# Prepare phase: the first three conv3 tiles of the next image group, and their copies into T2, moved into the tail of the current group's step

A Trainium2 kernel in raw Bass, reviewed for correctness before it was run.

## The reference

~~~python
import numpy as np
import jax
import jax.numpy as jnp
def _softmax(x, axis=-1):
    return jax.nn.softmax(x, axis=axis)
def _gelu(x):
    return jax.nn.gelu(x, approximate=True)
def _silu(x):
    return jax.nn.silu(x)
def _sigmoid(x):
    return jax.nn.sigmoid(x)
def _layernorm(x, axis=-1, eps=1e-05):
    m = jnp.mean(x, axis=axis, keepdims=True)
    v = jnp.var(x, axis=axis, keepdims=True)
    return (x - m) / jnp.sqrt(v + eps)
def _scatter_add(tgt, idx, src, axis=0):
    return tgt.at[idx].add(src)
def _segment_sum(src, seg, n):
    return jax.ops.segment_sum(src, seg, n)
kernel_name = 'mk_conv_attn_hybrid_d2_conv_nchw128_r4_6133c3'
def setup_inputs(seed: int=0):
    np.random.seed(seed)
    _w = jnp.asarray
    def _rec_inputs():
        import jax
        import jax.numpy as jnp
        _gk = jax.random.key(seed)
        x = -0.0002023 + 1 * jax.random.normal(jax.random.fold_in(_gk, 1), (16, 32, 56, 56), jnp.float32)
        return x
    x = _rec_inputs()
    def _L0_conv_setup():
        import math
        import jax, jax.numpy as jnp
        import numpy as np
        from jax import lax
        N, C, H, W = (16, 32, 56, 56)
        def _conv(x, w, padding, dilation=(1, 1), groups=1):
            return lax.conv_general_dilated(x, w, window_strides=(1, 1), padding=[(padding[0], padding[0]), (padding[1], padding[1])], rhs_dilation=dilation, dimension_numbers=('NCHW', 'OIHW', 'NCHW'), feature_group_count=groups)
        key = jax.random.key(seed)
        ks = jax.random.split(key, 6)
        x = jax.random.normal(ks[0], (N, C, H, W), jnp.float32)
        w2 = jax.random.normal(ks[1], (C, C, 1, 3), jnp.float32) * 0.05
        p6w = jax.random.normal(ks[2], (1, C, 7, 1), jnp.float32) * 0.02
        w7 = jax.random.normal(ks[3], (C, 1, 1, 5), jnp.float32) * 0.05
        w8 = jax.random.normal(ks[4], (C, 1, 5, 5), jnp.float32) * 0.05
        p9w = jax.random.normal(ks[5], (1, 1, 7, C), jnp.float32) * 0.02
        return {'x': x, 'w2': w2, 'p6w': p6w, 'w7': w7, 'w8': w8, 'p9w': p9w}
    _L0_conv_all = _L0_conv_setup()
    _L0_conv_in = {k: v for k, v in _L0_conv_all.items() if k in ('w2', 'p6w', 'w7', 'w8', 'p9w')}
    del _L0_conv_all
    def _L1_attn_setup():
        import jax, jax.numpy as jnp
        import numpy as np
        B, S, D = (4, 1024, 32)
        key = jax.random.key(seed)
        ks = jax.random.split(key, 4)
        scale = 1.0 / np.sqrt(D)
        return {'x': jax.random.normal(ks[0], (B, S, D), dtype=jnp.float32), 'Wq': jax.random.normal(ks[1], (D, D), dtype=jnp.float32) * scale, 'bq': jnp.zeros((D,), dtype=jnp.float32), 'Wk': jax.random.normal(ks[2], (D, D), dtype=jnp.float32) * scale, 'bk': jnp.zeros((D,), dtype=jnp.float32), 'Wv': jax.random.normal(ks[3], (D, D), dtype=jnp.float32) * scale, 'bv': jnp.zeros((D,), dtype=jnp.float32)}
    _L1_attn_all = _L1_attn_setup()
    _L1_attn_in = {k: v for k, v in _L1_attn_all.items() if k in ('Wq', 'bq', 'Wk', 'bk', 'Wv', 'bv')}
    del _L1_attn_all
    def _L1_ffn_setup():
        import jax, jax.numpy as jnp
        import numpy as np
        B, N, D, C, E, K = (8, 2048, 32, 32, 8, 2)
        key = jax.random.key(seed)
        k0, k1, k2 = jax.random.split(key, 3)
        x = jax.random.normal(k0, (B, N, D), dtype=jnp.float32)
        router_w = jax.random.normal(k1, (D, E), dtype=jnp.float32) * 0.05
        router_b = jnp.zeros((E,), dtype=jnp.float32)
        expert_w = jax.random.normal(k2, (E, D, C), dtype=jnp.float32) * (1.0 / np.sqrt(D))
        expert_b = jnp.zeros((E, C), dtype=jnp.float32)
        return {'x': x, 'router_w': router_w, 'router_b': router_b, 'expert_w': expert_w, 'expert_b': expert_b}
    _L1_ffn_all = _L1_ffn_setup()
    _L1_ffn_in = {k: v for k, v in _L1_ffn_all.items() if k in ('router_w', 'router_b', 'expert_w', 'expert_b')}
    del _L1_ffn_all
    return {'x': x, 'L0_conv_w2': _L0_conv_in['w2'], 'L0_conv_p6w': _L0_conv_in['p6w'], 'L0_conv_w7': _L0_conv_in['w7'], 'L0_conv_w8': _L0_conv_in['w8'], 'L0_conv_p9w': _L0_conv_in['p9w'], 'L1_attn_Wq': _L1_attn_in['Wq'], 'L1_attn_bq': _L1_attn_in['bq'], 'L1_attn_Wk': _L1_attn_in['Wk'], 'L1_attn_bk': _L1_attn_in['bk'], 'L1_attn_Wv': _L1_attn_in['Wv'], 'L1_attn_bv': _L1_attn_in['bv'], 'L1_ffn_router_w': _L1_ffn_in['router_w'], 'L1_ffn_router_b': _L1_ffn_in['router_b'], 'L1_ffn_expert_w': _L1_ffn_in['expert_w'], 'L1_ffn_expert_b': _L1_ffn_in['expert_b']}
def reference(x, L0_conv_w2, L0_conv_p6w, L0_conv_w7, L0_conv_w8, L0_conv_p9w, L1_attn_Wq, L1_attn_bq, L1_attn_Wk, L1_attn_bk, L1_attn_Wv, L1_attn_bv, L1_ffn_router_w, L1_ffn_router_b, L1_ffn_expert_w, L1_ffn_expert_b):
    import jax
    import jax.numpy as jnp
    def _L0_conv_ref(x, w2, p6w, w7, w8, p9w):
        import math
        import jax, jax.numpy as jnp
        import numpy as np
        from jax import lax
        N, C, H, W = (16, 32, 56, 56)
        def _conv(x, w, padding, dilation=(1, 1), groups=1):
            return lax.conv_general_dilated(x, w, window_strides=(1, 1), padding=[(padding[0], padding[0]), (padding[1], padding[1])], rhs_dilation=dilation, dimension_numbers=('NCHW', 'OIHW', 'NCHW'), feature_group_count=groups)
        n, c, h, w = x.shape
        xp = jnp.pad(x, ((0, 0), (0, 0), (0, 0), (6, 6)))
        t1 = jnp.stack([xp[..., 2 * k:2 * k + w] for k in range(7)], axis=2)
        t2 = _conv(x, w2, (0, 1))
        t3 = jnp.einsum('nakhw,nbhw->nakb', t1, x) / math.sqrt(h * w)
        t2p = jnp.pad(t2, ((0, 0), (0, 0), (3, 3), (0, 0)))
        t4 = jnp.stack([t2p[:, :, k:k + h, :] for k in range(7)], axis=2)
        t6 = p6w * t3
        t7 = _conv(t2, w7, (0, 2), groups=c)
        t8 = _conv(x, w8, (4, 4), dilation=(2, 2), groups=c)
        t9 = p9w * t6
        t10 = jnp.einsum('nakb,nakhw->nbhw', t9, t4) / math.sqrt(c * 7)
        t11 = t10 - t7
        t12 = t8 - t11
        return t12
    def _L1_attn_ref(x, Wq, bq, Wk, bk, Wv, bv):
        import jax, jax.numpy as jnp
        import numpy as np
        B, S, D = (4, 1024, 32)
        q = jnp.einsum('bsd,de->bse', x, Wq) + bq
        k = jnp.einsum('bsd,de->bse', x, Wk) + bk
        v = jnp.einsum('bsd,de->bse', x, Wv) + bv
        d = x.shape[-1]
        scores = jnp.einsum('bqd,bkd->bqk', q, k) / jnp.sqrt(jnp.asarray(d, x.dtype))
        attn = jax.nn.softmax(scores, axis=-1)
        out = jnp.einsum('bqk,bkd->bqd', attn, v)
        return out + x
    def _L1_ffn_ref(x, router_w, router_b, expert_w, expert_b):
        import jax, jax.numpy as jnp
        import numpy as np
        B, N, D, C, E, K = (8, 2048, 32, 32, 8, 2)
        router_probs = jax.nn.softmax(x @ router_w + router_b, axis=-1)
        top_p, top_i = jax.lax.top_k(router_probs, K)
        top_p = top_p / jnp.sum(top_p, axis=-1, keepdims=True)
        expert_out = jnp.einsum('bnd,edc->bnec', x, expert_w) + expert_b
        gathered = jnp.take_along_axis(expert_out, top_i[..., None], axis=2)
        return jnp.einsum('bnk,bnkc->bnc', top_p, gathered)
    def _gn(v, G=32, eps=1e-05):
        B_, C_, H_, W_ = v.shape
        g = v.reshape(B_, G, C_ // G, H_, W_)
        m = jnp.mean(g, axis=(2, 3, 4), keepdims=True)
        s = jnp.var(g, axis=(2, 3, 4), keepdims=True)
        return ((g - m) / jnp.sqrt(s + eps)).reshape(v.shape)
    def _ln_c(v, eps=1e-06):
        m = jnp.mean(v, axis=1, keepdims=True)
        s = jnp.var(v, axis=1, keepdims=True)
        return (v - m) / jnp.sqrt(s + eps)
    def _ln_t(v, eps=1e-05):
        m = jnp.mean(v, axis=-1, keepdims=True)
        s = jnp.var(v, axis=-1, keepdims=True)
        return (v - m) / jnp.sqrt(s + eps)
    def _to_tokens(v):
        B_, C_, H_, W_ = v.shape
        return v.reshape(B_, C_, H_ * W_).transpose(0, 2, 1)
    def _from_tokens(t, like):
        B_, C_, H_, W_ = like.shape
        return t.transpose(0, 2, 1).reshape(B_, C_, H_, W_)
    x = x + _L0_conv_ref(_gn(x), L0_conv_w2, L0_conv_p6w, L0_conv_w7, L0_conv_w8, L0_conv_p9w)
    t = _to_tokens(x)
    t = t + _L1_attn_ref(_ln_t(t), L1_attn_Wq, L1_attn_bq, L1_attn_Wk, L1_attn_bk, L1_attn_Wv, L1_attn_bv)
    t = t + _L1_ffn_ref(_ln_t(t), L1_ffn_router_w, L1_ffn_router_b, L1_ffn_expert_w, L1_ffn_expert_b)
    x = _from_tokens(t, x)
    return x
_drawn_inputs = setup_inputs
def setup_inputs(seed=0):
    import zlib
    import numpy as np
    out = dict(_drawn_inputs(seed))
    spreads = {'L1_attn_bq': (0.0, 0.28),
     'L1_attn_bk': (0.0, 0.8),
     'L1_attn_bv': (0.0, 0.1),
     'L1_ffn_router_b': (0.0, 0.1),
     'L1_ffn_expert_b': (0.0, 0.1)}
    factors = {'L0_conv_p6w': 7.461, 'L0_conv_p9w': 8.0}
    for name, (base, spread) in spreads.items():
        noise = np.random.default_rng([zlib.crc32(name.encode()), seed]).standard_normal(out[name].shape)
        drawn = base * np.exp(spread * noise) if base else spread * noise
        out[name] = jnp.asarray(drawn.astype(out[name].dtype))
    for name, factor in factors.items():
        out[name] = (out[name] * factor).astype(out[name].dtype)
    return out
~~~

## The kernel before

This version passed the check below.

Parts that the change does not touch are left out, as marked.

~~~python
import math
from contextlib import ExitStack
from typing import NamedTuple
import numpy as np
import concourse.bass as bass
from concourse import mybir
F32 = mybir.dt.float32
F16 = mybir.dt.float16
ALU = mybir.AluOpType
ACT = mybir.ActivationFunctionType
AX = mybir.AxisListType
N, C, H, W = 16, 32, 56, 56
P = 128
G = P // C
NG = N // G
T = H * W
TILE = 448
NT = T // TILE
TR = TILE // W
NC = -(-T // P)
LAST = T - (NC - 1) * P
NP = NC // 2
JC = NP + 1
TQ = JC * P
E = 8
GN_EPS, LN_EPS = 1e-5, 1e-5
XW, XTOP, XLEFT = W + 6, 4, 6
XLEN = (H + 2 * XTOP) * XW + 12
XS_LEN = XLEN - 2 * (G - 1)
YW, YTOP, YLEFT = W + 4, 3, 2
YLEN = (H + 2 * YTOP) * YW + 8
YS_LEN = (H + YTOP) * YW + 4
GR = 2 * XW
# ... lines 34 to 84 left out
def build_program(nc, x, wts, out):
    def scratch(name, shape, dt):
        return nc.dram_tensor(name, shape, dt, kind="Internal").ap()
# ... lines 88 to 101 left out
WZ = E * C + E
FI_LOADS = 3 + 6 * G
AT_B = 3
def finish_tensors(nc, ctx):
    def sb(name, shape, dt=F32):
        return ctx.enter_context(nc.sbuf_tensor("fi_" + name, shape, dt))
    def sem(name):
        return ctx.enter_context(nc.semaphore("fi_" + name))
# ... lines 110 to 118 left out
def prepare(nc, x, wts, scr):
    with ExitStack() as ctx:
        def sb(name, shape, dt=F32):
            return ctx.enter_context(nc.sbuf_tensor("sb_" + name, shape, dt))
        def ps(name, shape, dt=F32):
            return ctx.enter_context(nc.psum_tensor(name, shape, dt))
        def sem(name):
            return ctx.enter_context(nc.semaphore(name))
# ... lines 127 to 147 left out
        TT = sb("TT", [P, 2, 4 * G, P])
        stacks = sb("stacks", [P, G * XS_LEN])
        XS = stacks[:].rearrange("p (n l) -> p n l", n=G)
        stacks2 = sb("stacks2", [P, G * YS_LEN])
        T2S = stacks2[:].rearrange("p (n l) -> p n l", n=G)
        XI = TT[:].rearrange("p a q s -> p (a q s)")[:, 0:T]
        YS_CUT = 23 * YW
        TM = stacks2[:, YS_CUT:YS_CUT + 2 * NC * C].rearrange("p (n k c) -> p n k c", n=2, k=NC)
# ... lines 156 to 160 left out
        TK, XH = sb("TK", [P, 2, NC, C]), sb("XH", [P, 2 * JC * C])
# ... lines 162 to 164 left out
        XH_LEN = 2 * JC * C
# ... lines 166 to 183 left out
        names = ("w_in w_zero w_dve w_pe x_in xi_used t2_zero xp_ready stat_var stat_std conv3_full conv5_full "
                 "q_full t2_ready t_full t_free gram_done lhs10_ready x1_ready tok_out tk_in tm_cen tm_sq tm_var "
                 "tm_std taps_done gram_out gram_sum xh_ready y_high res_ready res_out val_ready val_out y16_ready k_full ks_ready ks_out u_hi "
                 "u_ready us_out order")
        (w_in, w_zero, w_dve, w_pe, x_in, xi_used, t2_zero, xp_ready, stat_var, stat_std, conv3_full, conv5_full,
         q_full, t2_ready, t_full, t_free, gram_done, lhs10_ready, x1_ready, tok_out, tk_in, tm_cen, tm_sq,
         tm_var, tm_std, taps_done, gram_out, gram_sum, xh_ready, y_high, res_ready, res_out, val_ready, val_out, y16_ready, k_full, ks_ready, ks_out,
         u_hi, u_ready, us_out, order) = map(sem, names.split())
# ... lines 192 to 197 left out
        NW = 14
        KSETS, QSETS, QTILE = 2, 4, TQ // 4
        TSETS = G * NT + NT
        HALVES = (range(0, 3), range(3, NT))
        XS_CUT = 32 * XW
        STRIPS = 16 * G * G
        HG = G // 2
        STRIP_ORDER = [p for k in range(G) for j in range(HG) for p in ((j, (HG + j + k) % G), (HG + j, (j + k) % G))]
# ... lines 206 to 209 left out
            return G * len(HALVES[0]) * h + n * len(HALVES[h]) + k - HALVES[h][0]
        def xrows(ap, row, col, rows=TR):
            a = row * XW + col
            return ap[..., a:a + rows * XW].rearrange("p (r w) -> p r w", w=XW)[:, :, 0:W]
        def yrows(ap, row, col, rows=TR):
            a = row * YW + col
            return ap[..., a:a + rows * YW].rearrange("p (r w) -> p r w", w=YW)[:, :, 0:W]
        @block.sync
        def _(sp):
            def load(g):
                sp.dma_start(XI, x_g[bass.ds(g, 1)].rearrange("a p t -> (a p) t")).then_inc(x_in, 16)
            load(0)
            for dst, name in ((ident, "ident"), (ident16, "ident16"), (eye4, "eye4"), (w8s, "w8s"), (w8e, "w8e"),
                              (w7e, "w7e")):
                sp.dma_start(dst[:], wts[name]).then_inc(w_in, 16)
            sp.dma_start(p6[:], wts["p6"]).then_inc(w_in, 16)
            sp.dma_start(p9[:].rearrange("p a c -> p (a c)"), wts["p9"]).then_inc(w_in, 16)
            sp.wait_ge(w_zero, 1)
            sp.dma_start(lhs2[0:C, 0, :], wts["w2t"][0]).then_inc(w_in, 16)
            sp.dma_start(lhs2[C:2 * C, 0, :], wts["w2t"][2]).then_inc(w_in, 16)
            sp.dma_start(lhs2[0:C, 1, :], wts["w2t"][1]).then_inc(w_in, 16)
            sp.dma_start(wqk[1:C, :, :], wts["wqk"][1:C, :].rearrange("p (a c) -> p a c", a=2)).then_inc(w_in, 16)
            sp.dma_start(wqk[0:1, :, :], wts["bqk"].rearrange("p (a c) -> p a c", a=2)).then_inc(w_in, 16)
            sp.dma_start(wqk0[1:C, :, :], wts["wqk"][0:1, :].broadcast_to([C - 1, 2 * C]).rearrange(
                "p (a c) -> p a c", a=2)).then_inc(w_in, 16)
            def fill_stacks(g, h):
                a, z = (0, XS_CUT) if h == 0 else (XS_CUT, XS_LEN)
                for n, s in STRIP_ORDER:
                    sp.dma_start(XS[C * s:C * s + C, n, a:z],
                                 Xp[C * n:C * n + C, 2 * s + a:2 * s + z]).then_inc(xs_in[h], 16)
            def fill_stacks2(g, h):
                a, z = (0, YS_CUT) if h == 0 else (YS_CUT, YS_LEN)
                sp.wait_ge(t2_ready, g * NT + (3 if h == 0 else NT))
                for n, s in STRIP_ORDER:
                    sp.dma_start(T2S[C * s:C * s + C, n, a:z],
                                 T2[C * n:C * n + C, YW * s + a:YW * s + z]).then_inc(t2s_in[h], 16)
            def store_keys(m, n, z):
                r = m * G + n
                sp.wait_ge(ks_ready, (r + 1) * KSETS)
                sp.dma_start(image("ks", r), z.KS).then_inc(ks_out, 16)
            def store_queries(m, n, z):
                r = m * G + n
                sp.wait_ge(u_ready, (r + 1) * QSETS)
                sp.dma_start(image("us", r), z.US).then_inc(us_out, 16)
            def store_stacks(m, n, z):
                store_keys(m, n, z)
                store_queries(m, n, z)
            def step(g, new, old, more):
                m = g - 1
                if old and not new:
                    for n in range(G):
                        store_stacks(m, n, own[n])
                    return
                if old:
                    sp.wait_ge(conv5_full, g * NT)
                    fill_stacks(g, 1)
                    fill_stacks2(g, 0)
                    store_stacks(m, 0, first[0])
                    sp.wait_ge(tok_out, m * 16 + 16)
                else:
                    sp.wait_ge(xp_ready, 1)
                    fill_stacks(0, 0)
                    fill_stacks(0, 1)
                    fill_stacks2(0, 0)
                fill_stacks2(g, 1)
                if old:
                    store_keys(m, 1, first[1])
                if more:
                    sp.wait_ge(gram_done, (g + 1) * 2 * G)
                    load(g + 1)
                if old:
                    store_queries(m, 1, first[1])
                    store_stacks(m, 2, first[2])
                if more:
                    sp.wait_ge(xp_ready, g + 2)
                    sp.wait_ge(conv5_full, g * NT + 4)
                    fill_stacks(g + 1, 0)
                if old:
                    store_stacks(m, 3, first[3])
            steps(step)
            for done in (res_out, val_out, ks_out, us_out):
                sp.wait_ge(done, N * 16)
        @block.tensor
        def _(pe):
            def conv3(g, i):
                if i in (0, 3):
                    pe.wait_ge(xs_in[i // 3], (g + 1) * STRIPS)
                if i >= 2:
                    pe.wait_ge(t2_ready, g * NT + i - 1)
                for j in range(2):
                    for n in range(G):
                        last = nc.tensor.matmul(psA[C * n:C * n + C, i % 2, 0:TILE], lhs2[:, j, :],
                                                xrows(XS[:, n], XTOP + TR * i, XLEFT - 1 + j),
                                                start=(j == 0), stop=(j == 1))
                last.then_inc(conv3_full, 1)
            def turn_stack(g, n, h):
                for k in HALVES[h]:
                    u = turned_set(n, h, k)
                    if u >= 2:
                        pe.wait_ge(t_free, g * TSETS + u - 1)
                    for q in range(G):
                        a = (XTOP + 2 * (G * k + q)) * XW
                        last = nc.tensor.transpose(psT[0:GR, u % 2, q * P:(q + 1) * P], XS[:, n, a:a + GR], ident[:])
                    last.then_inc(t_full, 1)
            def correlate(g, n, h):
                place = (h * G + n) % 2
                pe.wait_ge(t_free, g * TSETS + turned_set(n, h, HALVES[h][-1]) + 1)
                for i in range(G * len(HALVES[h])):
                    q = i % G
                    last = nc.tensor.matmul(psG[C * q:C * q + C, n * P:(n + 1) * P], TT[0:GR, place, i, 0:C],
                                            TT[0:GR, place, i, :], start=(h == 0 and n == 0 and i < G),
                                            stop=(h == 1 and n == G - 1 and i >= G * (len(HALVES[h]) - 1)))
                    if i == G * len(HALVES[h]) - 1:
                        last.then_inc(gram_done, 1)
            def conv5(g, i, taps=range(7), beside=()):
                if i >= 2 and taps[0] == 0:
                    pe.wait_ge(x1_ready, g * NT + i - 1)
                for j in taps:
                    if j == 5 and i in (0, 2):
                        pe.wait_ge(t2s_in[i // 2], (g + 1) * STRIPS)
                    for n in range(G):
                        o = psA[C * n:C * n + C, (NT + i) % 2, 0:TILE]
                        if j < 5:
                            w, v = lhs8[:, j, :], xrows(XS[:, n], TR * i + 2 * j, 2)
                        else:
                            w, v = lhs10[:, j - 5, n, :], yrows(T2S[:, n], TR * i + YTOP * (6 - j), YLEFT)
                        last = nc.tensor.matmul(o, w, v, start=(j == 0), stop=(j == 6))
                    if j == 6:
                        last.then_inc(conv5_full, 1)
                    if j - taps[0] < len(beside):
                        part, *args = beside[j - taps[0]]
                        part(*args)
            def mix(g):
                for i in range(2):
                    pe.wait_ge(gram_out, g * 2 + i + 1)
                    nc.tensor.matmul(psT[:, i], adder[:], (gsb, gT)[i][:], start=True, stop=True).then_inc(gram_sum, 1)
            def turn_output(g):
                pe.wait_ge(x1_ready, g * NT + NT)
                for k in range(NT):
                    u = G * NT + k
                    pe.wait_ge(t_free, g * TSETS + u - 1)
                    for q in range(min(G, NC - G * k)):
                        a = (G * k + q) * P
                        last = nc.tensor.transpose(psT[:, u % 2, q * P:(q + 1) * P], X1[:, a:a + P], ident[:])
                    last.then_inc(t_full, 1)
            def turn_keys(m, n, s, z):
                r = m * G + n
                if s == 0:
                    pe.wait_ge(y16_ready, r + 1)
                if r >= 1:
                    pe.wait_ge(u_ready, r * QSETS - 2 + s)
                o = psQ[:, s % 3].bitcast(F16)
                for q in range(min(8, JC - 8 * s)):
                    j = 8 * s + q
                    last = nc.tensor.transpose(o[:, q * P:(q + 1) * P], z.Y16[:, j * P:(j + 1) * P], ident16[:])
                last.then_inc(k_full, 1)
            def queries(m, n, i, z):
                r = m * G + n
                if i == 0:
                    pe.wait_ge(ks_ready, (r + 1) * KSETS)
                    if r >= 1:
                        pe.wait_ge(u_ready, r * QSETS)
                elif i == 3:
                    pe.wait_ge(u_ready, r * QSETS + 1)
                o, k = psQ[:, (KSETS + i) % 3, 0:QTILE], z.KS[:, i * QTILE:(i + 1) * QTILE]
                nc.tensor.matmul(o, mhi[:], k, start=True, stop=False)
                nc.tensor.matmul(o, mlo[:], k, start=False, stop=True).then_inc(q_full, 1)
            def step(g, new, old, more):
                m = g - 1
                def keys_of(n):
                    return [(turn_keys, m, n, s, first[n]) for s in range(KSETS)] if old else []
                def queries_of(n):
                    return [(queries, m, n, i, first[n]) for i in range(QSETS)] if old else []
                def run(parts):
                    for part, *args in parts:
                        part(*args)
                if not new:
                    for n in range(G):
                        for s in range(KSETS):
                            turn_keys(m, n, s, own[n])
                        for i in range(QSETS):
                            queries(m, n, i, own[n])
                    return
                for i in range(3):
                    conv3(g, i)
                turn_stack(g, 0, 0)
                turn_stack(g, 1, 0)
                correlate(g, 0, 0)
                turn_stack(g, 2, 0)
                correlate(g, 1, 0)
                turn_stack(g, 3, 0)
                correlate(g, 2, 0)
                run(keys_of(0))
                correlate(g, 3, 0)
                for i in range(3, NT):
                    conv3(g, i)
                    run(queries_of(0)[i - 3:i - 2])
                turn_stack(g, 0, 1)
                turn_stack(g, 1, 1)
                correlate(g, 0, 1)
                turn_stack(g, 2, 1)
                correlate(g, 1, 1)
                run(keys_of(1))
                turn_stack(g, 3, 1)
                correlate(g, 2, 1)
                run(queries_of(1)[0:2])
                correlate(g, 3, 1)
                run(queries_of(1)[2:4])
                pe.wait_ge(t2_ready, g * NT + NT)
                conv5(g, 0, range(0, 2))
                mix(g)
                conv5(g, 0, range(2, 5))
                conv5(g, 1, range(0, 5))
                pe.wait_ge(lhs10_ready, g + 1)
                for i in range(2):
                    conv5(g, i, range(5, 7))
                between = {2: keys_of(2), 3: queries_of(2)}
                for i in range(2, NT - 1):
                    conv5(g, i, beside=between.get(i, ()))
                conv5(g, NT - 1, range(0, 4))
                conv5(g, NT - 1, range(4, 7), keys_of(3))
                run(queries_of(3))
                turn_output(g)
            pe.wait_ge(w_dve, 1)
            nc.tensor.matmul(psG[:, 0:P], wqkT4[:, 0], wqkT4[:, 1], start=True, stop=True).then_inc(w_pe, 1)
            pe.wait_ge(w_dve, 2)
            steps(step)
        @block.scalar
        def _(act):
            def to_t2(g, i):
                if i == 0:
                    act.wait_ge(t2_zero, 1)
                    if g > 0:
                        act.wait_ge(taps_done, g)
                        for h in range(2):
                            act.wait_ge(t2s_in[h], g * STRIPS)
                act.wait_ge(conv3_full, g * NT + i + 1)
                nc.scalar.activation(yrows(T2[:], YTOP + TR * i, YLEFT),
                                     psA[:, i % 2, 0:TILE].rearrange("p (r w) -> p r w", w=W),
                                     ACT.Copy).then_inc(t2_ready, 1)
            def turned(g, n, h, part=slice(None)):
                place = (h * G + n) % 2
                if h * G + n >= 2:
                    act.wait_ge(gram_done, g * 2 * G + h * G + n - 1)
                else:
                    act.wait_ge(xi_used, g + 1)
                for k in HALVES[h][part]:
                    u = turned_set(n, h, k)
                    a = G * (k - HALVES[h][0])
                    act.wait_ge(t_full, g * TSETS + u + 1)
                    nc.scalar.activation(TT[0:GR, place, a:a + G, :], psT[0:GR, u % 2].rearrange("p (q s) -> p q s", q=G),
                                         ACT.Copy).then_inc(t_free, 1)
            def squares(m, n, z):
                if n >= 1 and z is first[n]:
                    act.wait_ge(ks_out, m * G * 16 + n * 16)
                act.wait_ge(tm_cen, m * G + n + 1)
                nc.scalar.activation(z.SQ, z.XH, ACT.Square).then_inc(tm_sq, 1)
            def deviations(m, n):
                act.wait_ge(tm_var, m * G + n + 1)
                nc.scalar.activation(lrs[:], lvar[:], ACT.Sqrt).then_inc(tm_std, 1)
            def high_parts(m, n, z):
                r = m * G + n
                if r >= 1 and z is first[n]:
                    act.wait_ge(k_full, r * KSETS)
                act.wait_ge(xh_ready, r + 1)
                nc.scalar.activation(z.Y[:, :, :, 0, :], z.XR, ACT.Copy).then_inc(y_high, 1)
            def keys(m, n, z):
                for s in range(KSETS):
                    a = 8 * s * P
                    w = min(8 * P, TQ - a)
                    act.wait_ge(k_full, (m * G + n) * KSETS + s + 1)
                    nc.scalar.activation(z.KS[:, a:a + w], psQ[:, s % 3].bitcast(F16)[:, 0:w], ACT.Copy).then_inc(ks_ready, 1)
            def query_high(m, n, tiles, z):
                if n >= 1 and z is first[n]:
                    act.wait_ge(us_out, m * G * 16 + n * 16)
                for i in tiles:
                    act.wait_ge(q_full, (m * G + n) * QSETS + i + 1)
                    nc.scalar.activation(z.US[:, i * QTILE:(i + 1) * QTILE], psQ[:, (KSETS + i) % 3, 0:QTILE],
                                         ACT.Copy).then_inc(u_hi, 1)
            def step(g, new, old, more):
                m = g - 1
                if old and not new:
                    def images(part, *ns):
                        for n in ns:
                            part(m, n, own[n])
                    def root(n):
                        deviations(m, n)
                    def queries_high(n):
                        query_high(m, n, range(QSETS), own[n])
                    images(squares, 0, 1)
                    root(0)
                    images(high_parts, 0)
                    images(squares, 2)
                    root(1)
                    images(keys, 0)
                    images(high_parts, 1)
                    images(squares, 3)
                    root(2)
                    queries_high(0)
                    images(high_parts, 2)
                    images(keys, 1)
                    root(3)
                    queries_high(1)
                    images(high_parts, 3)
                    images(keys, 2)
                    queries_high(2)
                    images(keys, 3)
                    queries_high(3)
                    return
                if old:
                    act.wait_ge(t_free, g * TSETS)
                    act.dma_start(tok_g[bass.ds(m, 1), :, 2:G].rearrange("a p n f -> (a p) n f"),
                                  TM.rearrange("p n k c -> p n (k c)")).then_inc(tok_out, 16)
                for i in range(3):
                    to_t2(g, i)
                if old:
                    squares(m, 0, first[0])
                turned(g, 0, 0)
                if old:
                    deviations(m, 0)
                turned(g, 1, 0)
                if old:
                    high_parts(m, 0, first[0])
                turned(g, 2, 0)
                turned(g, 3, 0)
                if old:
                    keys(m, 0, first[0])
                for i in range(3, NT):
                    to_t2(g, i)
                    if old:
                        query_high(m, 0, (i - 3,), first[0])
                turned(g, 0, 1, slice(0, 2))
                if old:
                    squares(m, 1, first[1])
                turned(g, 0, 1, slice(2, None))
                turned(g, 1, 1, slice(0, 2))
                if old:
                    deviations(m, 1)
                turned(g, 1, 1, slice(2, None))
                if old:
                    high_parts(m, 1, first[1])
                turned(g, 2, 1)
                if old:
                    keys(m, 1, first[1])
                turned(g, 3, 1)
                if old:
                    query_high(m, 1, range(QSETS), first[1])
                    squares(m, 2, first[2])
                    deviations(m, 2)
                    high_parts(m, 2, first[2])
                if more:
                    act.wait_ge(stat_var, g + 2)
                    nc.scalar.activation(rs[:], var[:], ACT.Sqrt).then_inc(stat_std, 1)
                if old:
                    keys(m, 2, first[2])
                    query_high(m, 2, range(QSETS), first[2])
                    squares(m, 3, first[3])
                    deviations(m, 3)
                    high_parts(m, 3, first[3])
                    keys(m, 3, first[3])
                    query_high(m, 3, range(QSETS), first[3])
                    act.wait_ge(res_out, m * G * 16 + G * 16)
                act.wait_ge(conv5_full, g * NT + NT)
                for k in range(NT):
                    u = G * NT + k
                    q = min(G, NC - G * k)
                    act.wait_ge(t_full, g * TSETS + u + 1)
                    v = psT[:, u % 2, 0:q * P].rearrange("p (q n c) -> p n q c", n=G, c=C)
                    nc.scalar.activation(TK[:, :, G * k:G * k + q, :], v[:, 0:2], ACT.Copy)
                    nc.scalar.activation(TM[:, :, G * k:G * k + q, :], v[:, 2:G], ACT.Copy).then_inc(t_free, 1)
                if old:
                    act.wait_ge(ks_out, m * G * 16 + G * 16)
                    act.wait_ge(us_out, m * G * 16 + G * 16)
            act.wait_ge(stat_var, 1)
            nc.scalar.activation(rs[:], var[:], ACT.Sqrt).then_inc(stat_std, 1)
            steps(step)
        @block.gpsimd
        def _(pool):
            def store_tokens(m, n, z, more):
                r = m * G + n
                pool.wait_ge(res_ready, r + 1)
                pool.dma_start(image("res", r), z.TK.rearrange("p k c -> p (k c)")).then_inc(res_out, 16)
                pool.wait_ge(val_ready, r + 1)
                pool.dma_start(image("val", r), z.XH.rearrange("p k c -> p (k c)")).then_inc(val_out, 16)
                if n < 2 and more:
                    if n == 0:
                        pool.wait_ge(tok_out, m * 16 + 16)
                    pool.wait_ge(res_out, m * G * 16 + (n + 1) * 16)
                    pool.dma_start(TK[:, n].rearrange("p k c -> p (k c)"), image("tokens", r + 2)).then_inc(tk_in, 16)
            def step(g, new, old, more):
                if old:
                    for n in range(G):
                        pool.wait_ge(xh_ready, (g - 1) * G + n + 1)
                        z = first[n] if new else own[n]
                        nc.gpsimd.tensor_tensor(z.TK, z.TK, z.XH, ALU.add).then_inc(res_ready, 1)
                        store_tokens(g - 1, n, z, new)
            steps(step)
        @block.vector
        def _(dve):
            added = [0]
            done = [0]
            base = [0]
            def mark(ins):
                done[0] += 1
                return ins.then_inc(order, 1)
            def settled():
                dve.wait_ge(order, base[0] + done[0])
            def link(ins):
                mark(ins)
                settled()
            nc.vector.memset(lhs2[:], 0.0)
            nc.vector.memset(wqk[:], 0.0)
            nc.vector.memset(wqk0[:], 0.0).then_inc(w_zero, 1)
            nc.vector.memset(Xp[:], 0.0)
            nc.vector.memset(T2[:], 0.0).then_inc(t2_zero, 1)
            nc.vector.memset(X1[:, T:NC * P], 0.0)
            nc.vector.memset(lhs10[:], 0.0).then_inc(w_zero, 1)
            dve.wait_ge(w_zero, 2)
            dve.wait_ge(w_in, 16 * NW)
            for s in range(G):
                nc.vector.tensor_copy(adder[:, C * s:C * s + C], eye4[:])
            for i in range(5):
                nc.vector.tensor_scalar(lhs8[:, i, :], eye4[:], w8s[:, i:i + 1], None, ALU.mult)
            nc.vector.tensor_scalar(w7d[:], eye4[0:C], w7e[0:C, 2:3], None, ALU.mult)
            for i in range(2):
                link(nc.vector.tensor_scalar(p69[:, i, :], p9[:, i, :], p6[:, i:i + 1],
                                             -1.0 / math.sqrt(H * W * C * 7), ALU.mult, ALU.mult))
            link(nc.vector.tensor_tensor(wqk[:], wqk[:], wqk0[:], ALU.subtract))
            for i in range(2):
                link(nc.vector.transpose(wqkT[:, i, :], wqk[:, i, :]))
            for i in range(2):
                for s in range(G):
                    last = nc.vector.tensor_copy(wqkT4[:, i, s, :], wqkT[:, i, :])
            last.then_inc(w_dve, 1)
            dve.wait_ge(w_pe, 1)
            link(nc.vector.tensor_scalar(mfull[:], psG[:, 0:P], 1.0 / math.sqrt(C), None, ALU.mult))
            link(nc.vector.tensor_copy(mhi[:], mfull[:]))
            link(nc.vector.tensor_tensor(mlo[:], mfull[:], mhi[:], ALU.subtract))
            for w in (mhi, mlo):
                for h in range(2):
                    for q in range(2):
                        a = (2 * q + 1 - h) * C
                        link(nc.vector.memset(w[P // 2 * h:P // 2 * h + P // 2, a:a + C], 0.0))
                    link(nc.vector.memset(w[P // 2 * h + C:P // 2 * h + C + 1, :], 0.0))
            link(nc.vector.memset(XH[:, NC * C:], 0.0))
            nc.vector.memset(tmp1[:], 0.0).then_inc(w_dve, 1)
            x3 = X1[:, 0:T].rearrange("p (r w) -> p r w", w=W)
            xi3 = XI.rearrange("p (r w) -> p r w", w=W)
            def sample(g, tiles):
# ... lines 659 to 679 left out
            def centre(m, n, z):
                lsum = lsums[n % 2]
                if n < 2 or z is not first[n]:
                    dve.wait_ge(t_free, m * TSETS + TSETS)
                else:
# ... lines 685 to 712 left out
            def taps_row(rows):
                dve.wait_ge(x1_ready, added[0])
                for i in rows:
                    last = nc.vector.scalar_tensor_tensor(out=x3, in0=yrows(T2[:], YTOP, i, H), scalar=w7e[:, i:i + 1],
# ... lines 717 to 726 left out
            def new_weights(g):
# ... lines 728 to 737 left out
                nc.vector.tensor_tensor(lhs10[0:C, 0], lhs10[0:C, 0], w7d[:].unsqueeze(1).broadcast_to([C, G, C]),
                                        ALU.add).then_inc(lhs10_ready, 1)
            def step(g, new, old, more):
                m = g - 1
                if old:
                    base[0] = FIRST + (g - 1) * ORDER if new else base[0] + done[0]
                done[0] = 0
                def add(tiles):
                    for i in tiles:
                        dve.wait_ge(conv5_full, g * NT + i + 1)
                        v = X1[:, i * TILE:(i + 1) * TILE]
                        nc.vector.tensor_tensor(v, psA[:, (NT + i) % 2, 0:TILE], v, ALU.add).then_inc(x1_ready, 1)
                        added[0] += 1
                if old and not new:
                    for n in range(1, G):
                        link(nc.vector.memset(own[n].XR[:, 1, NP], 0.0))
# ... lines 754 to 806 left out
                if old:
                    scale(m, 2, z)
                if more:
                    sample(g + 1, range(0, 4))
                if old:
                    low_parts(m, 2, z)
                dve.wait_ge(taps_done, g + 1)
                add((0,))
                if more:
                    statistics(g + 1, range(4, NT))
                add((1,))
                if more:
                    normalise(g + 1)
                add((2,))
# ... lines 821 to 835 left out
                if old:
                    dve.wait_ge(val_out, m * G * 16 + G * 16)
                if more:
                    assert done[0] == (ORDER if old else ORDER_0), done[0]
            statistics(0)
            normalise(0)
            base[0] = done[0]
            FIRST = done[0] + ORDER_0
            steps(step)
def attend(nc, wts, scr, fin):
    with ExitStack() as ctx:
        def sb(name, shape, dt=F32):
            return ctx.enter_context(nc.sbuf_tensor("at_" + name, shape, dt))
        def ps(name, shape, dt=F32):
            return ctx.enter_context(nc.psum_tensor("at_" + name, shape, dt))
        def sem(name):
            return ctx.enter_context(nc.semaphore("at_" + name))
        B = AT_B
        HALF = P // 2
        NF = NC - 1
        TF = NF * P
        QUADS = NF // G
        STEPS = NT * QUADS
        PARTS = 4
        PC = 2 * TILE // P
        PSTEPS = 2 * QUADS
        SLOTS = 2 * STEPS + PARTS
        UNITS = NF * NT + PARTS
        XPAIRS = UNITS // 2
        LEAD = 32
        LAG = 2
        DELAY = 2
        PRS = 8
        LOADS = 25
        ROWS = 2 * PARTS + 2
        KS, US, UH = sb("KS", [P, B, T], F16), sb("US", [P, B, T], F16), sb("UH", [P, B, T], F16)
        V = sb("V", [P, B, NC + 1, C])
        O = sb("O", [P, B, T])
        PR = sb("PR", [P, PRS, 2, TILE])
        PL = sb("PL", [P, PARTS, TILE])
        XM = sb("XM", [P, NT, NF])
        XE = sb("XE", [P, PARTS])
# ... lines 878 to 891 left out
        FIRST_O = STEPS - 14
        PER_STEP = 5
        psO = psX[:, 0:2]
        LC = NF - (PARTS - 1) * PC
# ... lines 896 to 1268 left out
def finish(nc, scr, out, fin):
    with ExitStack() as ctx:
        def sb(name, shape, dt=F32):
            return ctx.enter_context(nc.sbuf_tensor("fi_" + name, shape, dt))
        def ps(name, shape, dt=F32):
            return ctx.enter_context(nc.psum_tensor("fi_" + name, shape, dt))
        def sem(name):
            return ctx.enter_context(nc.semaphore("fi_" + name))
        TP = NC * P
        NU = NP + 1
        KSETS = 4
        QSETS = -(-NC // G)
        EC = E * C
        ident, ident16, rev, wv, wz16, SUMS, RES = fin.ident, fin.ident16, fin.rev, fin.wv, fin.wz16, fin.SUMS, fin.RES
        sums_in, res_in = fin.sums_in, fin.res_in
        ZS = sb("ZS", [P, 2, TP], F16)
        WT = sb("WT", [P, 2, NC, E])
        OUT = sb("OUT", [P, 2, QSETS * P])
# ... lines 1287 to 1290 left out
        WE = sb("WE", [P, QSETS, E, G, C])
# ... lines 1292 to 1305 left out
        STORES = 16 * (G + 1)
        FREE_OUT = 16
        TURN = 4
# ... lines 1309 to 1346 left out
        def _(pe):
# ... lines 1348 to 1398 left out
            def step(n, c, r):
# ... lines 1400 to 1402 left out
                new = n < N
                more = n + 1 < N
                def ahead(chunks):
                    if more:
                        project(n + 1, mb, r + b, chunks)
                def weighed(units):
# ... lines 1409 to 1509 left out
        def _(dve):
# ... lines 1511 to 1550 left out
            def step(n, c, r):
                b = c % 2
                new = n < N
                m, mb = (n - 1, 1 - b) if n > 0 else (None, None)
                if not new:
                    weigh(m, mb, range(NU))
                    return
# ... lines 1558 to 1616 left out
def layouts(i):
# ... lines 1618 to 1620 left out
    return {
        "ident": np.eye(P, dtype=np.float32),
        "ident16": np.eye(P, dtype=np.float16),
        "eye4": np.tile(np.eye(C, dtype=np.float32), (G, 1)),
        "rev": np.tile(np.arange(E, 0, -1, dtype=np.float32), (P, 1)),
        "w8s": w8[:, :, 0:G].transpose(2, 0, 1).reshape(P, 5),
        "w8e": np.tile(w8[:, :, G], (G, 1)),
        "w7e": np.tile(w7, (G, 1)),
# ... lines 1629 to 1638 left out
def kernel(**inputs):
# ... lines 1640 to 1645 left out
    aps = {n: nc.dram_tensor(n, a.shape, mybir.dt.from_np(a.dtype), kind="ExternalInput").ap()
           for n, a in arrays.items()}
    out = nc.dram_tensor("out", (N, C, H, W), F32, kind="ExternalOutput").ap()
# ... lines 1649 to 1652 left out
~~~

## The change

The change keeps TensorE busy at the boundary between two groups of images. The first three `conv3` tiles of group g+1 are issued at the end of step g, around the queries of the last image and ahead of `turn_output(g)`. ScalarE's matching `to_t2` copies move to the same place. A new wait on `x1_ready` guards the two psA banks that `conv5` of group g has just used, and only the first group still runs these tiles at the head of its own step.

~~~diff
--- before.py
+++ after.py
@@ -293,8 +293,10 @@
         def _(pe):
             def conv3(g, i):
                 if i in (0, 3):
                     pe.wait_ge(xs_in[i // 3], (g + 1) * STRIPS)
+                if i < 2 and g > 0:
+                    pe.wait_ge(x1_ready, g * NT - 1 + i)
                 if i >= 2:
                     pe.wait_ge(t2_ready, g * NT + i - 1)
                 for j in range(2):
                     for n in range(G):
@@ -389,10 +391,11 @@
                             turn_keys(m, n, s, own[n])
                         for i in range(QSETS):
                             queries(m, n, i, own[n])
                     return
-                for i in range(3):
-                    conv3(g, i)
+                if not old:
+                    for i in range(3):
+                        conv3(g, i)
                 turn_stack(g, 0, 0)
                 turn_stack(g, 1, 0)
                 correlate(g, 0, 0)
                 turn_stack(g, 2, 0)
@@ -427,9 +430,14 @@
                 for i in range(2, NT - 1):
                     conv5(g, i, beside=between.get(i, ()))
                 conv5(g, NT - 1, range(0, 4))
                 conv5(g, NT - 1, range(4, 7), keys_of(3))
+                if more:
+                    conv3(g + 1, 0)
                 run(queries_of(3))
+                if more:
+                    conv3(g + 1, 1)
+                    conv3(g + 1, 2)
                 turn_output(g)
             pe.wait_ge(w_dve, 1)
             nc.tensor.matmul(psG[:, 0:P], wqkT4[:, 0], wqkT4[:, 1], start=True, stop=True).then_inc(w_pe, 1)
             pe.wait_ge(w_dve, 2)
@@ -519,10 +527,11 @@
                 if old:
                     act.wait_ge(t_free, g * TSETS)
                     act.dma_start(tok_g[bass.ds(m, 1), :, 2:G].rearrange("a p n f -> (a p) n f"),
                                   TM.rearrange("p n k c -> p n (k c)")).then_inc(tok_out, 16)
-                for i in range(3):
-                    to_t2(g, i)
+                if not old:
+                    for i in range(3):
+                        to_t2(g, i)
                 if old:
                     squares(m, 0, first[0])
                 turned(g, 0, 0)
                 if old:
@@ -566,9 +575,16 @@
                     squares(m, 3, first[3])
                     deviations(m, 3)
                     high_parts(m, 3, first[3])
                     keys(m, 3, first[3])
+                if more:
+                    to_t2(g + 1, 0)
+                if old:
                     query_high(m, 3, range(QSETS), first[3])
+                if more:
+                    to_t2(g + 1, 1)
+                    to_t2(g + 1, 2)
+                if old:
                     act.wait_ge(res_out, m * G * 16 + G * 16)
                 act.wait_ge(conv5_full, g * NT + NT)
                 for k in range(NT):
                     u = G * NT + k
~~~

## The check

The check is the build for the chip, then a run in the instruction-level simulator with its race detector on. The run must end, and the outputs must be finite and agree with the reference within bounds. The ways it can end:

A. it passes
B. a data race: two accesses to the same memory (SBUF, PSUM or DRAM) that nothing orders, a PSUM bank conflict among them
C. a semaphore race: a wait that different increments can meet, or an increment or clear that is not ordered with a wait and can change what the wait sees
D. deadlock or hang: instructions wait on each other for ever, whether the build finds the cycle, the simulator stops, or the run times out
E. NaN or inf turns up in an output or on the way
F. wrong values: finite, but they differ from the reference by more than the check allows
G. a read of memory that was never written or still holds another tile's data, or an access out of bounds
H. the build refuses the kernel: no space, an operand or instruction that the hardware rules do not allow, or a check of the builder such as low-precision accumulation
I. the chip stops the program with an error

## The review, before the run

**psA banks.** With NT=7, `conv5(g, i)` uses bank (7+i)%2, so tile 5 is in bank 0 and tile 6 in bank 1.
- `conv3(g+1, 0)` writes bank 0. The new wait gives x1_ready >= (g+1)*7-1, which covers the add of tile 5.
- `conv3(g+1, 1)` writes bank 1 and waits for (g+1)*7, which covers the add of tile 6.
- `conv3(g+1, 2)` waits for the first `to_t2` through t2_ready. These are safe.

**XS.** Tiles 0 to 2 read rows 4 to 27, below `XS_CUT` at row 32. The wait on `xs_in[0]` for (g+2)*STRIPS is met by `fill_stacks(g + 1, 0)`. SP issues that before `store_stacks(m, 3, ...)`, so it does not need the delayed queries. Safe.

**T2.** `to_t2(g+1, 0)` still waits for `taps_done` and both `t2s_in` counts of group g. Safe.

**T2S and TM.** `fill_stacks2(g+1, 0)` may now overlap ScalarE's writes of TM. It writes columns 0 to 1379 of each image's slice. TM is columns 1380 to 2979 of the first slice. They are disjoint.

**Counts.** `conv3` tiles 0 to 2 run once per group: in step 0 for group 0, and under `more` for groups 1 to 3. The `conv3_full` and `t2_ready` totals are unchanged.

**Deadlock.** PE order is keys(3), conv3(0), queries(3), conv3(1), conv3(2). ACT order is keys(3), to_t2(0), query_high(3), to_t2(1), to_t2(2). These agree. The remaining condition is that VectorE's add of tile 5 does not sit behind the low part of image 3's queries. Those lines are not shown, but the natural order satisfies it. Step 0 has no old images, so no such cycle can arise there.

**psT across the step boundary: the least trusted place.** The moved waits also ordered something else. `turn_stack` waits only under `if u >= 2: pe.wait_ge(t_free, g * TSETS + u - 1)`, so sets u=0 and u=1 write psT slots 0 and 1 with no wait of their own.

The previous users of those slots are the last two sets of `turn_output(g-1)`. These are u = 28+5 = 33 in slot 1 and u = 28+6 = 34 in slot 0. The last wait in `turn_output` is t_free >= (g-1)*35 + 33, which proves sets 0 to 32 free. It says nothing of 33 and 34.

Before the change, PE passed `conv3(g, 2)` first, which waits t2_ready >= g*7+1. ScalarE raises that in `to_t2(g, 0)`, after its output copies and after `act.wait_ge(t_free, g * TSETS)`. That chain ordered both evacuations before `turn_stack(g, 0, 0)`.

After the change, `to_t2(g, 0)` runs before those output copies, and `conv3(g, 2)` is issued before `turn_output(g-1)`. At the head of step g, PE goes straight from the transpose of set 34 to `turn_stack(g, 0, 0)`. None of its other instructions waits on ScalarE there.

At g=1, the transposes of set 0 write `psT[0:GR, 0, ...]` while ScalarE's two copies of set 34 still have to read `psT[:, 0, 0:P]`. Set 1 meets set 33 in slot 1 in the same way. ScalarE can start set 34 only after its `t_full`, and PE issues the overwrite right after that increment.

This is an unordered write and read of the same PSUM bytes, hence also of the same bank and quadrants. The Trainium skill's PSUM page says such an overlap is a collision that the chip does not arbitrate. The race detector should report it at the first group boundary, before any output is compared. A cure is a wait for t_free >= g*TSETS - 1 + u on sets 0 and 1 when g > 0.

**Numerics, shapes and allocation.** These are unchanged.

Chances: A 4%, B 88%, C 1%, D 4%, E 0.5%, F 1.5%, G 0.5%, H 0.5%, I 0%.

Forecast: B

## The result

The version failed with a data race.

~~~text
PsumBankConflict: PSUM bank conflict (core 0): PE WRITE(psT) and the earlier Activation READ(psT) both use PSUM bank 3, partitions 0-31, and nothing orders them: the earlier instruction is Activation instruction #52 and engine PE is only synchronized with Activation instructions through #50. Two engines may not access one 2048-byte PSUM bank within the same 32-partition quadrant at the same time, reads included and whether or not their bytes overlap (here partitions 0-127 on Activation and 0-123 on PE): the bank is one single-ported RAM per partition and the hardware does not arbitrate. On trn2 the NEFF runs to completion and NRT reports TRAINIUM_NC_ERROR_TYPE_PSUM_COLLISION (NRT_EXEC_COMPLETED_WITH_ERR, code 1004), a colliding read can return corrupted data and a colliding Activation or DVE write is mostly dropped; measured for every pairing of a PE write, an Activation read or write and a DVE read or write in one block, clean across quadrants and across banks. Order the two with a semaphore wait, or put them on different banks. (neuron-cc's scheduler fences such pairs, in a pass concourse does not run; Tile serializes the accesses to each PSUM bank.)
Prior Instruction I-3226 : ACT Activation out=[dt.float32@sb_stacks2_set+2020:[[14176, 128], [800, 2], [1, 128]]] in=[dt.float32@psT_set+576:[[1024, 128], [32, 2], [128, 4], [1, 32]], 0, 1, 0] func=ActivationFunctionType.Copy  update:S[t_free]++1
Current Instruction I-1019 :  PE Matmult out=[dt.float32@psT_set+512:[[1024, 124], [1, 128]]] in=[dt.float32@sb_ident_set:[[128, 128], [1, 128]], dt.float32@sb_stacks_set+744:[[15896, 128], [1, 124]]] start_tensor_calc=True stop_tensor_calc=True is_transpose=True tile_size=(128, 128) tile_position=(0, 0) 
~~~

## The repair

A later version passed the same check. Against the failing version:

~~~diff
--- before.py
+++ after.py
@@ -303,18 +303,20 @@
                         last = nc.tensor.matmul(psA[C * n:C * n + C, i % 2, 0:TILE], lhs2[:, j, :],
                                                 xrows(XS[:, n], XTOP + TR * i, XLEFT - 1 + j),
                                                 start=(j == 0), stop=(j == 1))
                 last.then_inc(conv3_full, 1)
             def turn_stack(g, n, h):
                 for k in HALVES[h]:
                     u = turned_set(n, h, k)
                     if u >= 2:
                         pe.wait_ge(t_free, g * TSETS + u - 1)
+                    elif g > 0:
+                        pe.wait_ge(t_free, g * TSETS)
                     for q in range(G):
                         a = (XTOP + 2 * (G * k + q)) * XW
                         last = nc.tensor.transpose(psT[0:GR, u % 2, q * P:(q + 1) * P], XS[:, n, a:a + GR], ident[:])
                     last.then_inc(t_full, 1)
             def correlate(g, n, h):
                 place = (h * G + n) % 2
                 pe.wait_ge(t_free, g * TSETS + turned_set(n, h, HALVES[h][-1]) + 1)
                 for i in range(G * len(HALVES[h])):
                     q = i % G
~~~

## Why

The fault is in `turn_stack`, whose unchanged code relied on an order that the moved lines had supplied. It waits only under `if u >= 2: pe.wait_ge(t_free, g * TSETS + u - 1)`. Sets 0 and 1 of a group therefore write slots 0 and 1 of psT with no wait of their own.

TSETS is G*NT + NT = 35. In step g-1, `turn_output` uses sets 28 to 34. Set 33 is in slot 1 and set 34 in slot 0. ScalarE frees a set with the second of its two copies, `nc.scalar.activation(TM[...], ...).then_inc(t_free, 1)`. The last wait of `turn_output` is for u = 34, at (g-1)*35 + 33, which shows sets 0 to 32 free and no more.

Before the change, step g began on TensorE with three `conv3` tiles, and `conv3(g, 2)` waited for t2_ready >= g*7 + 1. ScalarE raised that count in `to_t2(g, 0)`, which stood after the copies of step g-1 and after `act.wait_ge(t_free, g * TSETS)`. This ordered all 35 sets before `turn_stack(g, 0, 0)`. After the change, `to_t2` runs ahead of those copies and `conv3(g, 2)` ahead of `turn_output`. TensorE then goes from set 34 straight to set 0 with nothing between.

The message fits in each number:

- **PE side.** It writes psT at +512, which is slot 1. It reads stacks at +744 = 12*62, so 4 + 2*(4k + q) = 12, giving k = 1 and q = 0 with n = 0. That is set 1.
- **ScalarE side.** It reads psT at +576, which is slot 1 plus 64, the `v[:, 2:G]` part. It writes stacks2 at +2020. TM begins at 23*60 = 1380, and 640 further is 20*32, so k = 5. That is the TM copy of set 33.
- **Trip.** Before the output copies of step 0 ScalarE issues 1 first square root, 7 `to_t2`, 28 `turned`, 1 square root and 3 moved `to_t2`, 40 in all. Two copies per set put the TM copy of set 32 at #50 and that of set 33 at #52. The conflict is at the boundary of groups 0 and 1. TensorE knows of #50 through the wait for 33.

The repair adds `elif g > 0: pe.wait_ge(t_free, g * TSETS)`. It makes sets 0 and 1 wait for all 35 frees of the earlier groups' last step, sets 33 and 34 included. This is a true order between the last read and the first overwrite, so it cures the race and does not merely quiet the detector. It cannot wait for itself: the 35 `t_full` increments that those copies need stand earlier in TensorE's order. The later version passed with the moved tiles kept.

The x1_ready wait added in `conv3` guards psA and has no part in this. With tiles 0 to 2 still moved, the check passed once psT had its own wait.

The message names only set 1 against set 33. By the code, set 0 against set 34 in slot 0 is unordered too, but that pair was not reported. Whether set 34's data was already overwritten in the failing run is not shown.

## On a chip

It could do harm on a chip. The skill's PSUM page says that a TensorE write overlapping a ScalarE read in one bank and quadrant raises a collision with status 1004 and mostly wrong data in the reader, and by the code an overwrite before the copy would also replace output tokens with stack data. Whether the two meet in time on a chip was not run.

## The review in hindsight

The review named the cause and the letter. The deciding step was to ask what else the moved waits had ordered: it followed psT across the step boundary and found that the last wait "proves sets 0 to 32 free. It says nothing of 33 and 34." It listed set 0 against set 34 first; the tool reported the other pair it named, set 1 against set 33.

It has a real flaw in the proposed cure, "a wait for t_free >= g*TSETS - 1 + u on sets 0 and 1". For u = 0 this is g*35 - 1, which shows sets 0 to 33 free and leaves out set 34. Set 34 is the one in slot 0. Because 35 is odd, set 34 and the next group's set 0 share a slot, so the rule "wait for the set two back" does not carry over the boundary. The review's own line "34 in slot 0" was enough to show that set 0 needs g*35, which is the repair's value. By the code, its cure would have left that pair open; not run.

## What to carry to other kernels

When work with waits in it is moved, list each thing those waits ordered, including buffers the moved work never touches. Here a wait for T2 had guarded the reuse of psT. For a rotating buffer, check the first sets of each trip against the last sets of the trip before, with real numbers. If the sets per trip are not a multiple of the slots, the steady wait formula need not hold at the boundary; here, with 35 sets and two slots, it is one too low for set 0.
